# A change to a kernel

A Trainium2 kernel in raw Bass. Each change is traced through the code before it is run; then its result is given, and at the end why.

## The inputs

From the reference program:

~~~python
kernel_name = 'mk_macaron_d2_jaxref_r8_5f0de3'
~~~

The reference program's inputs, by name, type and shape:

~~~text
L0_attn_tokens: float32 [4, 512, 128]
L0_attn_norm_w: float32 [128]
L0_attn_Wq: float32 [128, 1024]
L0_attn_Wkv: float32 [128, 2048]
L0_attn_Wout: float32 [1024, 128]
L0_attn_Wg: float32 [128, 16]
L0_ffn_W1: float32 [512, 128]
L0_ffn_b1: float32 [512]
L0_ffn_W2: float32 [128, 512]
L0_ffn_b2: float32 [128]
L1_attn_ln_gamma: float32 [128]
L1_attn_ln_beta: float32 [128]
L1_attn_w_qkv: float32 [3072, 128]
L1_attn_w_out: float32 [128, 1024]
L1_attn_b_out: float32 [128]
L1_ffn_Wg: float32 [128, 8]
L1_ffn_bg: float32 [8]
L1_ffn_W1: float32 [8, 128, 512]
L1_ffn_W2: float32 [8, 512, 128]
L1_ffn_W3: float32 [8, 128, 512]
~~~

## The kernel

This version passes the check below. Parts that the changes do not touch are left out, as marked.

~~~python
import math
from contextlib import ExitStack
import concourse.bass as bass
from concourse import mybir
from concourse.bass import ds
F32 = mybir.dt.float32
F16 = mybir.dt.float16
BF16 = mybir.dt.bfloat16
I32 = mybir.dt.int32
U32 = mybir.dt.uint32
ALU = mybir.AluOpType
ACT = mybir.ActivationFunctionType
AX = mybir.AxisListType
PHASES = ("ffn", "attn0", "ffn", "moe", "attn1", "moe")
def macaron_block(nc: bass.Bass, ins, out, phases):
    tokens = ins["L0_attn_tokens"]
    NB, SEQ, D = tokens.shape
    P = 128
    TOK = NB * SEQ
    NT = TOK // P
    TPB = SEQ // P
    CH = 512
    NCH = TOK // CH
    TPC = CH // P
    INNER = ins["L0_attn_Wq"].shape[1]
    HEADS = ins["L0_attn_Wg"].shape[1]
    DH = INNER // HEADS
    PAIRS = HEADS // 2
    ITEMS = NB * PAIRS
    DFF = ins["L0_ffn_W1"].shape[0]
    FB = DFF // P
    EXPERTS, _, H = ins["L1_ffn_W1"].shape
    HB = H // P
    TOPK = 2
    ETILES = (TOPK * TOK + EXPERTS * (P - 1)) // P
    W_UP = 64.0
    LN_EPS = 1e-5
    RMS_EPS = 2.0 ** -23
    Q_UP = W_UP * DH ** -0.5
    EXP_LIFT = 4.0
    NEG = -1e30
    assert (P, CH, 2 * DH, TPC, TPB, HB) == (128, 512, 128, 4, 4, 4) and D == P
    ctx = ExitStack()
    with ctx:
        def sb(name, shape, dt):
            return ctx.enter_context(nc.sbuf_tensor(name, shape, dt))
        def sem(name):
            return ctx.enter_context(nc.semaphore(name))
        X = sb("X", [P, NT, D], F32)
        XN = sb("XN", [P, NT, D], F32)
        XTh = sb("XTh", [P, TOK], F16)
        XTl = sb("XTl", [P, TOK], F16)
        T32 = sb("T32", [P, CH], F32)
        ident = sb("ident", [P, P], F32)
        identh = sb("identh", [P, P], F16)
        identb = sb("identb", [P, P], BF16)
        mask_qk = sb("mask_qk", [P, CH], F32)
        mask_kq = sb("mask_kq", [P, P], BF16)
        ones32 = sb("ones32", [P, P], F32)
        onesh = sb("onesh", [P, P], F16)
        sel = sb("sel", [P, P], F16)
        before = sb("before", [P, P], F16)
        neghalf = sb("neghalf", [P, NT], F32)
        bst = sb("bst", [P, NT, 6], F32)
        mv = sb("mv", [P, NT, 2], F32)
        rstd = sb("rstd", [P, NT], F32)
        pw = sb("pw", [P, 4, NT], F32)
        b1c = sb("b1c", [P, FB], F32)
        b2h = sb("b2h", [P, D], F32)
        bout = sb("bout", [P, D], F32)
        normw = sb("normw", [P, 1], F32)
        gamma = sb("gamma", [P, 1], F32)
        beta = sb("beta", [P, 1], F32)
        bgate = sb("bgate", [P, EXPERTS], F32)
        F1 = sb("F1", [P, FB, P], F16)
        F2 = sb("F2", [P, FB, D], F16)
        fsm = sb("fsm", [P, 2, 4], F32)
        WQh = sb("WQh", [P, INNER], F16)
        WQl = sb("WQl", [P, INNER], F16)
# ... lines 80 to 101 left out
        ARENA = 19712
        GRING = 3
        arena = sb("arena", [P, ARENA], F32)
        used = [0]
        def carve(shape, dt):
            size = math.prod(shape)
            words = size if dt in (F32, I32, U32) else size // 2
            at = used[0]
            used[0] += words
            assert used[0] <= ARENA, used[0]
            v = arena[:, at:at + words]
            if dt != F32:
                v = v.bitcast(dt)
            names = "abcdef"[:len(shape)]
            if len(shape) > 1:
                v = v.rearrange(f"p ({' '.join(names)}) -> p {' '.join(names)}",
                                **{c: s for c, s in zip(names, shape)})
            return v
        h32 = carve([2, CH], F32)
        HH = carve([2, FB, CH], F16)
        HL = carve([2, FB, CH], F16)
        used[0] = 0
        RING = 4
        QKh = carve([RING, 2, CH], F16)
        QKl = carve([RING, 2, CH], F16)
        VH = carve([RING, TPB, 2, DH + 2], F16)
        VL = carve([RING, TPB, 2, DH], F16)
        PCOLS = 1280
        P32 = carve([2, PCOLS], F32)
        PH = carve([2, 2, PCOLS], F16)
        PL = carve([2, 2, PCOLS], F16)
        NM = carve([2, CH], F16)
        MX = carve([TPB, 2, DH], F16)
        O32 = carve([TPB, 2, DH], F32)
        OTh = carve([CH], F16)
        OTl = carve([CH], F16)
        osc = carve([2, 2, TPB], F32)
        masked = carve([2, CH], F32)
        MX_DONE = (0, 2, 6, 8)
        used[0] = 0
        XSs = carve([NT, TOPK, 2, D], F16)
        XSt = carve([ETILES, 2 * D], F16)
        Gy = XSs.rearrange("p a b c d -> p (a b c d)").bitcast(F32)
        used[0] = NT * TOPK * D + ETILES * D
        logits = carve([NT, EXPERTS], F32)
        top8 = carve([NT, 8], F32)
        idx8 = carve([NT, 8], U32)
        idxf = carve([TOPK, NT], F32)
        hot = carve([TOPK, NT, EXPERTS], F32)
        hoth = carve([NT, EXPERTS], F16)
        prod = carve([TOPK, NT, EXPERTS], F32)
        wts = carve([4, NT], F32)
        posf = carve([TOPK, NT], F32)
# ... lines 155 to 163 left out
        SA = carve([2, H], F32)
        G32 = carve([2, H], F32)
        GH = carve([GRING, HB, P], F16)
        GL = carve([GRING, HB, P], F16)
        YS = carve([2, D], F32)
        ps = ctx.enter_context(nc.psum_tensor("ps", [P, 8, CH], F32))
        x_sorted = nc.dram_tensor("x_sorted", (ETILES * P, 2 * D), F16).ap()
        y_sorted = nc.dram_tensor("y_sorted", (ETILES * P, D), F32).ap()
# ... lines 172 to 179 left out
        s_pool_step = sem("pool_step")
# ... lines 181 to 213 left out
        s_nm_ps = sem("nm_ps")
        s_nm_sb = sem("nm_sb")
        s_st_ps = sem("st_ps")
        s_ex_p = sem("ex_p")
# ... lines 218 to 246 left out
        def stored(m, parity):
            return m * ((ETILES + 1 - parity) // 2)
        def stepper(eng, chain):
            n = [0]
            def step(ins):
                n[0] += 1
                ins.then_inc(chain, 1)
                eng.wait_ge(chain, n[0])
            return step
        plan = []
        seen = {"norm": 0, "ffn": 0, "attn": 0, "moe": 0}
# ... lines 258 to 284 left out
        NPIECE = len(pieces)
        def stage_as(i):
            src, cols = pieces[i][0], pieces[i][1]
            s = stage[:, i % 2, 0:cols]
            if len(src.shape) == 3:
                return s.rearrange("p (a b) -> p a b", a=src.shape[1])
            if len(src.shape) == 4:
                return s.rearrange("p (a b c) -> p a b c", a=src.shape[1], b=src.shape[2])
            return s
        LAGS = (0, 1, 2, 3, 4)
        def items(t):
            return tuple(t - lag if 0 <= t - lag < ITEMS else None for lag in LAGS)
        def seq_of(j):
            return j // PAIRS
        def run_items(body):
            for t in range(ITEMS + LAGS[-1]):
                body(t)
        MAX_UNITS = (((3, 0),), ((2, 0), (0, 3 * P)), ((1, 0),))
        EXP_UNITS = (((0, 0),), ((1, 0), (3, 3 * P)), ((2, 0),))
        UNIT_AT = (0, CH, 2 * CH)
        UNIT_W = (CH, CH, 2 * P)
        KEY_AT = {k: UNIT_AT[u] + at for u, unit in enumerate(EXP_UNITS) for k, at in unit}
        TLAGS = (0, 1, 3)
        def run_tiles(m, stages):
            for t in range(ETILES + TLAGS[-1]):
                for f, lag in zip(stages, TLAGS):
                    if f is not None and 0 <= t - lag < ETILES:
                        f(t - lag, ETILES * m + t - lag)
        def second_weights(i):
            bank = ps[:, 4 + i % 2, :]
            if i < 6:
                h_, l_, up = ((WQh, WQl, Q_UP), (WKh, WKl, W_UP), (WVh, WVl, W_UP))[i // 2]
                c = CH * (i % 2)
                return h_[:, c:c + CH], l_[:, c:c + CH], bank, up
            c = 4 * (i - 6)
            return WOh[:, c:c + 4], WOl[:, c:c + 4], bank.rearrange("p (c n) -> p c n", c=4), W_UP
# ... lines 321 to 349 left out
                    sp.wait_ge(s_xs_sent, 16 * TOPK * NT * (m + 1))
                    sp.wait_ge(s_zero_in, 16)
                    sp.dma_start(XSt, x_sorted.rearrange("(t p) d -> p t d", p=P)).then_inc(s_xs_in, 16)
                    base = ETILES * m
                    for t in range(ETILES):
                        sp.wait_ge(s_y_sb, base + t + 1)
                        sp.dma_start(y_sorted[t * P:(t + 1) * P, :], YS[:, t % 2, :]).then_inc(s_y_out[t % 2], 16)
            sp.wait_ge(s_x_done, len(plan))
            sp.dma_start(out.rearrange("b (t p) d -> p (b t) d", p=P), X[:]).then_inc(s_out_done, 16)
            sp.wait_ge(s_out_done, 16)
        @block.gpsimd
        def _(pool):
            g = nc.gpsimd
            step = stepper(pool, s_pool_step)
            g.memset(ones32[:], 1.0)
            g.memset(onesh[:], 1.0)
            step(g.memset(sel[:], 0.0))
            step(g.memset(sel[0:1], 1.0))
            step(g.memset(sel[DH:DH + 1], 1.0))
            g.memset(neghalf[:], -0.5)
            g.memset(mask_qk[:], 0.0)
            step(g.memset(mask_kq[:], 0.0))
            g.affine_select(out=ident[:], in_=ones32[:], pattern=[[-1, P]], compare_op=ALU.is_equal, fill=0.0,
                            base=0, channel_multiplier=1)
            g.affine_select(out=before[:], in_=onesh[:], pattern=[[1, P]], compare_op=ALU.is_gt, fill=0.0,
                            base=0, channel_multiplier=-1)
            g.affine_select(out=mask_qk[:, CH - P:CH], in_=mask_qk[:, CH - P:CH], pattern=[[-1, P]],
                            compare_op=ALU.is_ge, fill=NEG, base=0, channel_multiplier=1)
            step(g.affine_select(out=mask_kq[:], in_=mask_kq[:], pattern=[[1, P]], compare_op=ALU.is_ge, fill=NEG,
                                 base=0, channel_multiplier=-1))
            g.tensor_copy(identh[:], ident[:])
            g.iota(iota_e[:], pattern=[[0, NT], [1, EXPERTS]], base=0, channel_multiplier=0,
                   allow_small_or_imprecise_dtypes=True)
            g.iota(iota_t[:], pattern=[[1, ETILES], [0, EXPERTS]], base=0, channel_multiplier=0,
                   allow_small_or_imprecise_dtypes=True)
            step(g.memset(upto[:], 1.0))
            g.affine_select(out=upto[:], in_=upto[:], pattern=[[1, EXPERTS], [-1, EXPERTS]], compare_op=ALU.is_ge,
                            fill=0.0, base=0, channel_multiplier=0)
            step(g.tensor_copy(identb[:], ident[:]))
            pool.wait_ge(s_small_in, 16 * 7)
            step(g.tensor_scalar(b2h[:], b2h[:], 0.5, None, ALU.mult))
            g.tensor_scalar(small[:, 4:5], b2h[:, 0:1], 0.0, None, ALU.mult).then_inc(s_const_pool, 1)
            if "moe" in phases:
                zeros = XTh[:, 0:2 * D]
                step(g.memset(zeros, 0.0))
                g.dma_start(x_sorted.rearrange("(t p) d -> p t d", p=P),
                            zeros.unsqueeze(1).broadcast_to([P, ETILES, 2 * D])).then_inc(s_zero_in, 16)
                pool.wait_ge(s_zero_in, 16)
            def norm(n, twice_normed):
                pool.wait_ge(s_ln_mv, n + 1)
                var = mv[:, :, 1]
                step(g.tensor_scalar(pw[:, 0, :], var, LN_EPS, None, ALU.add))
                if twice_normed is None:
                    g.tensor_tensor(rstd[:], pw[:, 0, :], neghalf[:], ALU.pow).then_inc(s_ln_rstd, 1)
                    return
                step(g.tensor_tensor(pw[:, 1, :], pw[:, 0, :], neghalf[:], ALU.pow))
                step(g.tensor_tensor(pw[:, 2, :], pw[:, 1, :], pw[:, 1, :], ALU.mult))
                step(g.tensor_tensor(pw[:, 3, :], pw[:, 2, :], var, ALU.mult))
                step(g.tensor_scalar(pw[:, 3, :], pw[:, 3, :], twice_normed, None, ALU.add))
                step(g.tensor_tensor(pw[:, 2, :], pw[:, 3, :], neghalf[:], ALU.pow))
                g.tensor_tensor(rstd[:], pw[:, 1, :], pw[:, 2, :], ALU.mult).then_inc(s_ln_rstd, 1)
            based = [0]
            def add_to_x(row, n):
                pool.wait_ge(s_ln_xn, NCH * (n + 1))
                g.tensor_tensor(X[:], X[:], row.unsqueeze(1).broadcast_to([P, NT, D]), ALU.add
                                ).then_inc(s_x_based, 1)
                based[0] += 1
                pool.wait_ge(s_x_based, based[0])
            def ffn(n, f):
                add_to_x(b2h[:], n)
                for u in range(NCH * FB):
                    c = u // FB
                    pool.wait_ge(s_h_relu, NCH * FB * f + u + 1)
                    if c >= 2:
                        pool.wait_ge(s_dn_ps, NCH * f + c - 1)
                    g.tensor_copy(HH[:, c % 2, u % FB, :], h32[:, u % 2, :]).then_inc(s_h_hi, 1)
            def attention(n, a, second):
                if second:
                    add_to_x(bout[:], n)
                pool.wait_ge(s_ln_lo, NCH * (n + 1))
                base = a * ITEMS
                g.memset(MX, 0.0)
                g.memset(VH, 1.0).then_inc(s_att_set, 1)
                def body(t):
                    p, m, s, v, o = items(t)
                    if s is None:
                        return
                    j = base + s
                    b = s & 1
                    for u in range(3):
                        cols = slice(UNIT_AT[u], UNIT_AT[u] + UNIT_W[u])
                        if u == 0:
                            pool.wait_ge(s_ph_act, j + 1)
                        else:
                            pool.wait_ge(s_ex_p, 3 * j + u + 1)
                            g.tensor_copy(PH[:, b, :, cols], P32[:, :, cols]).then_inc(s_ph_pool, 1)
                            pool.wait_ge(s_ph_pool, 2 * j + u)
                        g.tensor_tensor(PL[:, b, :, cols], P32[:, :, cols], PH[:, b, :, cols], ALU.subtract
                                        ).then_inc(s_pl, 1)
                run_items(body)
            def moe(n, m):
                for j in range(TOPK):
                    for t in range(NT):
                        if j == 0 and t == 0:
                            pool.wait_ge(s_r_pos, m + 1)
                            pool.wait_ge(s_zero_in, 16)
# ... lines 456 to 476 left out
        def _(act):
            a_ = nc.scalar
            for i, (src, cols, view, hi, lo, up) in enumerate(pieces):
                act.wait_ge(s_w_in[i % 2], 16 * (i // 2 + 1))
                a_.activation(hi, view(stage[:, i % 2, 0:cols]), ACT.Copy, scale=up).then_inc(s_w_hi, 1)
            def norm(n, mode):
                for c in range(NCH):
                    act.wait_ge(s_ln_tp, NCH * n + c + 1)
                    o = XTh[:, c * CH:(c + 1) * CH]
                    if mode == "plain":
                        ins_ = a_.activation(o, ps[:, c % 2, :], ACT.Copy)
                    elif mode == "scaled":
                        ins_ = a_.activation(o, ps[:, c % 2, :], ACT.Copy, scale=normw[:])
                    else:
                        ins_ = a_.activation(o, ps[:, c % 2, :], ACT.Identity, scale=gamma[:], bias=beta[:])
                    ins_.then_inc(s_ln_hi, 1)
            def ffn(n, f):
                for u in range(NCH * FB):
                    act.wait_ge(s_up_ps, NCH * FB * f + u + 1)
                    if u >= 2:
                        act.wait_ge(s_h_lo, NCH * FB * f + u - 1)
                    a_.activation(h32[:, u % 2, :], ps[:, 2 + u % 2, :], ACT.Relu,
                                  bias=b1c[:, u % FB:u % FB + 1]).then_inc(s_h_relu, 1)
            def attention(n, a, second):
                base = a * ITEMS
                if second:
                    for i in range(8):
                        act.wait_ge(s_w_tp, i + 1)
                        hi, lo, src, up = second_weights(i)
                        a_.activation(hi, src, ACT.Copy, scale=up).then_inc(s_w_hi, 1)
                else:
                    act.wait_ge(s_g_ps, 1)
                    a_.activation(gates[:].rearrange("p a b -> p (a b)"), ps[:, 2, 0:NT * HEADS], ACT.Exp,
                                  scale=-1.0 / W_UP).then_inc(s_g_exp, 1)
                act.wait_ge(s_att_set, a + 1)
                def body(t):
                    p, m, s, v, o = items(t)
                    def exps(u):
                        j = base + s
                        act.wait_ge(s_st_ps, 3 * j + u + 1)
                        if s >= 1:
                            act.wait_ge(s_pl, 3 * j - 3 + u + 1)
                        a_.activation(P32[:, :, UNIT_AT[u]:UNIT_AT[u] + UNIT_W[u]], ps[:, 4:6, 0:UNIT_W[u]], ACT.Exp
                                      ).then_inc(s_ex_p, 1)
                    def p_high():
                        j = base + s
                        act.wait_ge(s_ex_p, 3 * j + 1)
                        if s >= 2:
                            act.wait_ge(s_av_ps, j - 1)
                        a_.activation(PH[:, s & 1, :, 0:CH], P32[:, :, 0:CH], ACT.Copy).then_inc(s_ph_act, 1)
                    def qk_high():
                        j = base + p
                        act.wait_ge(s_qk_ps, j + 1)
                        if p >= RING:
                            act.wait_ge(s_st_ps, 3 * (j - RING) + 3)
                        a_.activation(QKh[:, p % RING], ps[:, 0:2, :], ACT.Copy, scale=1.0 / W_UP).then_inc(s_qk_hi, 1)
                    def turned_high():
                        j = base + o
                        act.wait_ge(s_ot_ps, j + 1)
                        if o >= 1:
                            act.wait_ge(s_op_ps, j)
                        a_.activation(OTh, ps[:, 7, :], ACT.Copy).then_inc(s_oth_sb, 1)
                    def v_high():
                        j = base + p
                        act.wait_ge(s_v_ps, j + 1)
                        if p >= RING:
                            act.wait_ge(s_av_ps, j - RING + 1)
                        a_.activation(VH[:, p % RING, :, :, 0:DH],
                                      ps[:, 0, :].rearrange("p (a b c) -> p a b c", a=TPB, b=2), ACT.Copy,
                                      scale=1.0 / W_UP).then_inc(s_v_hi, 1)
                    def minus_max():
                        j = base + m
                        act.wait_ge(s_nm_ps, j + 1)
                        if m >= 2:
                            act.wait_ge(s_st_ps, 3 * (j - 2) + 3)
                        a_.activation(NM[:, m & 1], ps[:, 2, :], ACT.Copy, scale=-1.0, bias=EXP_LIFT
                                      ).then_inc(s_nm_sb, 1)
                    if s is not None:
                        exps(0)
                    if p is not None:
                        qk_high()
                    if o is not None:
                        turned_high()
                    if s is not None:
                        exps(1)
                        p_high()
                    if p is not None:
                        v_high()
                    if s is not None:
                        exps(2)
                    if m is not None:
                        minus_max()
                run_items(body)
            def moe(n, m):
                act.wait_ge(s_r_exp, 2 * m + 1)
                a_.activation(wts[:, 1, :], wts[:, 0, :], ACT.Exp).then_inc(s_r_exp, 1)
                def transposed(t, w):
                    act.wait_ge(s_t_ps, w + 1)
                    if t >= 2:
                        act.wait_ge(s_ab_ps, w - 1)
                    a_.activation(XTt[:, t % 2], ps[:, 0, 0:2 * P].rearrange("p (a b) -> p a b", a=2), ACT.Copy
                                  ).then_inc(s_t_sb, 1)
                def gate(t, w):
                    act.wait_ge(s_ab_ps, w + 1)
                    if t >= 2:
                        act.wait_ge(s_g32_rdy, w - 1)
                    a_.activation(SA[:, t % 2, :], ps[:, 1 + t % 2, :], ACT.Silu, scale=1.0 / W_UP).then_inc(s_a_sb, 1)
                run_tiles(m, (transposed, gate, None))
            for ph, n in plan:
# ... lines 586 to 593 left out
        def _(dve):
            v_ = nc.vector
            step = stepper(dve, s_dve_step)
            if "ffn" in phases:
# ... lines 598 to 602 left out
                for k in range(2):
                    step(v_.tensor_scalar(fsm[:, k, 1:2], ps[:, 0, k:k + 1], 1.0 / (DFF * D), 1e-5, ALU.mult, ALU.add))
                    step(v_.tensor_scalar(fsm[:, k, 2:3], fsm[:, k, 1:2], 0.5, None, ALU.mult))
                    step(v_.tensor_scalar(fsm[:, k, 3:4], fsm[:, k, 1:2], -0.5, None, ALU.mult))
                    w = XN[:, FB * k:FB * (k + 1), :]
                    low = XN[:, 2 * FB + FB * k:2 * FB + FB * (k + 1), :]
# ... lines 609 to 614 left out
            for i, (src, cols, view, hi, lo, up) in enumerate(pieces):
                dve.wait_ge(s_w_hi, i + 1)
                v_.scalar_tensor_tensor(lo, view(stage[:, i % 2, 0:cols]), up, hi, ALU.mult, ALU.subtract
                                        ).then_inc(s_w_lo, 1)
            def norm(n, mode):
# ... lines 620 to 630 left out
                for t in range(NT):
                    ins_ = v_.tensor_scalar(XN[:, t, :], X[:, t, :], mv[:, t, 0:1], rstd[:, t:t + 1],
                                            ALU.subtract, ALU.mult)
                    if t % TPC == TPC - 1:
                        ins_.then_inc(s_ln_xn, 1)
                for c in range(NCH):
                    dve.wait_ge(s_ln_hi, NCH * n + c + 1)
                    h = XTh[:, c * CH:(c + 1) * CH]
                    l = XTl[:, c * CH:(c + 1) * CH]
                    src = ps[:, c % 2, :]
                    if mode == "plain":
                        ins_ = v_.tensor_tensor(l, src, h, ALU.subtract)
                    elif mode == "scaled":
                        ins_ = v_.scalar_tensor_tensor(l, src, normw[:], h, ALU.mult, ALU.subtract)
                    else:
                        if c:
                            dve.wait_ge(s_ln_lo, NCH * n + c)
                        step(v_.tensor_scalar(T32[:], src, gamma[:], beta[:], ALU.mult, ALU.add))
                        ins_ = v_.tensor_tensor(l, T32[:], h, ALU.subtract)
                    ins_.then_inc(s_ln_lo, 1)
            def ffn(n, f, np_):
                def x_add(c):
                    dve.wait_ge(s_dn_ps, NCH * f + c + 1)
                    xs = X[:, TPC * c:TPC * (c + 1), :]
                    ins_ = v_.scalar_tensor_tensor(xs, ps[:, 4 + c % 2, :].rearrange("p (t d) -> p t d", t=TPC), 0.5,
                                                   xs, ALU.mult, ALU.add)
                    ins_.then_inc(s_x_att, 1)
# ... lines 658 to 666 left out
            def attention(n, a, second, xa, np_, fb):
                base = a * ITEMS
                if second:
                    dve.wait_ge(s_x_based, np_)
                    for i in range(8):
                        dve.wait_ge(s_w_hi, NPIECE + i + 1)
                        hi, lo, src, up = second_weights(i)
                        v_.scalar_tensor_tensor(lo, src, up, hi, ALU.mult, ALU.subtract).then_inc(s_w_lo, 1)
                else:
                    dve.wait_ge(s_g_exp, 1)
                    step(v_.tensor_scalar(gates[:], gates[:], 1.0, None, ALU.add))
                dve.wait_ge(s_att_set, a + 1)
                def body(t):
                    p, m, s, v, o = items(t)
                    def maxima(u):
# ... lines 682 to 686 left out
                        for i, at in MAX_UNITS[u]:
                            w = P * (i + 1)
                            for x in range(2):
                                n_ += 1
                                if n_ >= 3:
                                    dve.wait_ge(s_mx_red, n_ - 2)
                                v_.tensor_tensor_reduce(masked[:, x, 0:w], ps[:, 2 + x, at:at + w],
                                                        mask_qk[:, CH - w:CH], 1.0, NEG, ALU.add, ALU.max,
                                                        accum_out=MX[:, i, x, 0:1]).then_inc(s_mx_red, 1)
                    def qk_low():
                        j, r = base + p, p % RING
                        dve.wait_ge(s_qk_hi, j + 1)
                        v_.scalar_tensor_tensor(QKl[:, r], ps[:, 0:2, :], 1.0 / W_UP, QKh[:, r], ALU.mult, ALU.subtract
                                                ).then_inc(s_qk_lo, 1)
                    def turned_low():
                        dve.wait_ge(s_oth_sb, base + o + 1)
                        v_.tensor_tensor(OTl, ps[:, 7, :], OTh, ALU.subtract).then_inc(s_otl_sb, 1)
                    def v_low():
                        r = p % RING
                        dve.wait_ge(s_v_hi, base + p + 1)
                        v_.scalar_tensor_tensor(VL[:, r].rearrange("p a b c -> p (a b) c"),
                                                ps[:, 0, :].rearrange("p (a c) -> p a c", a=2 * TPB), 1.0 / W_UP,
                                                VH[:, r].rearrange("p a b c -> p (a b) c")[:, :, 0:DH],
                                                ALU.mult, ALU.subtract
                                                ).then_inc(s_v_lo, 1)
                    def evacuate():
# ... lines 713 to 716 left out
                        if not second:
                            q = seq_of(v) * TPB
                            h = (v % PAIRS) * 2
                            v_.tensor_tensor(osc[:, 0], den, gates[:, q:q + TPB, h:h + 2].rearrange("p a x -> p x a"),
                                             ALU.mult).then_inc(s_o_f, 1)
                            dve.wait_ge(s_o_f, fb + 2 * v + 1)
                            den = osc[:, 0]
# ... lines 724 to 730 left out
                    def add_out():
                        dve.wait_ge(s_op_ps, base + o + 1)
                        dve.wait_ge(s_x_att, xa + o)
                        q = seq_of(o) * TPB
                        xs = X[:, q:q + TPB, :]
                        v_.scalar_tensor_tensor(xs, ps[:, 1, :].rearrange("p (t d) -> p t d", t=TPB), 1.0 / W_UP, xs,
                                                ALU.mult, ALU.add).then_inc(s_x_att, 1)
                    if m is not None:
                        maxima(0)
# ... lines 740 to 753 left out
            def moe(n, m):
# ... lines 755 to 822 left out
                def result(t, w):
                    k = t % 2
                    dve.wait_ge(s_y_ps, w + 1)
                    if t >= 2:
                        dve.wait_ge(s_y_out[k], (t // 2) * 16 + 16 * stored(m, k))
                    v_.tensor_scalar(YS[:, k, :], ps[:, 5 + k, 0:D], 0.5 / W_UP, None, ALU.mult).then_inc(s_y_sb, 1)
                run_tiles(m, (None, product, result))
                dve.wait_ge(s_xs_sent, 16 * TOPK * NT * (m + 1))
# ... lines 831 to 856 left out
        def _(pe):
            mm = nc.tensor.matmul
            pe.wait_ge(s_const_pool, 1)
            if "ffn" in phases:
# ... lines 861 to 864 left out
                for k in range(2):
                    pe.wait_ge(s_f_tern, k + 1)
                    for c in range(FB):
                        ins_ = nc.tensor.transpose(ps[:, 1 + k, c * P:(c + 1) * P], XN[:, FB * k + c, :], ident[:])
                    ins_.then_inc(s_f_tp, 1)
                pe.wait_ge(s_f_got, 2)
            def norm(n):
                for c in range(NCH):
                    pe.wait_ge(s_ln_xn, NCH * n + c + 1)
                    if c >= 2:
                        pe.wait_ge(s_ln_lo, NCH * n + c - 1)
                    for i in range(TPC):
                        ins_ = nc.tensor.transpose(ps[:, c % 2, i * P:(i + 1) * P], XN[:, TPC * c + i, :], ident[:])
                    ins_.then_inc(s_ln_tp, 1)
            def split_mm(dst, sh, sl, mh, ml, inc=None):
                mm(dst, sh, mh, start=True, stop=False)
                mm(dst, sh, ml, start=False, stop=False)
                ins_ = mm(dst, sl, mh, start=False, stop=True)
                if inc is not None:
                    ins_.then_inc(inc, 1)
                return ins_
            def ffn(n, f):
                def down(c):
                    pe.wait_ge(s_h_lo, NCH * FB * f + FB * (c + 1))
                    for i in range(TPC):
                        for k in range(FB):
                            for part in (HH, HL):
                                ins_ = mm(ps[:, 4 + c % 2, i * D:(i + 1) * D], part[:, c % 2, k, i * P:(i + 1) * P],
                                          F2[:, k, :], start=(k == 0 and part is HH), stop=(k == FB - 1 and part is HL))
                    ins_.then_inc(s_dn_ps, 1)
                for c in range(NCH):
                    pe.wait_ge(s_ln_lo, NCH * n + c + 1)
                    for k in range(FB):
                        u = FB * c + k
                        if u >= 2:
                            pe.wait_ge(s_h_relu, NCH * FB * f + u - 1)
                        mm(ps[:, 2 + u % 2, :], F1[:, k, :], XTh[:, c * CH:(c + 1) * CH], start=True, stop=False)
                        mm(ps[:, 2 + u % 2, :], F1[:, k, :], XTl[:, c * CH:(c + 1) * CH], start=False, stop=True
                           ).then_inc(s_up_ps, 1)
                    if c >= 1:
                        down(c - 1)
                down(NCH - 1)
            def attention(n, a, second, xa):
                base = a * ITEMS
                pe.wait_ge(s_ln_lo, NCH * (n + 1))
                if second:
                    for i in range(8):
# ... lines 912 to 918 left out
                        for b in range(4):
# ... lines 920 to 924 left out
                            else:
                                src = stage[:, 0, (c - 24) * P:(c - 23) * P]
                            ins_ = nc.tensor.transpose(ps[:, 4 + i % 2, b * P:(b + 1) * P], src, ident[:])
                        ins_.then_inc(s_w_tp, 1)
                    pe.wait_ge(s_w_lo, NPIECE + 8)
                else:
                    pe.wait_ge(s_w_lo, NPIECE)
                    for t in range(NT):
                        tok = slice(t * P, (t + 1) * P)
                        split_mm(ps[:, 2, t * HEADS:(t + 1) * HEADS], XTh[:, tok], XTl[:, tok], WGh[:], WGl[:],
                                 s_g_ps if t == NT - 1 else None)
                    pe.wait_ge(s_g_exp, 1)
                pe.wait_ge(s_att_set, a + 1)
                def body(t):
                    p, m, s, v, o = items(t)
                    def project_qk():
                        j = base + p
                        if p >= 1:
                            pe.wait_ge(s_v_lo, j)
                        if p >= LAGS[-1] + 1:
                            pe.wait_ge(s_x_att, xa + p - LAGS[-1])
                        hp = slice((p % PAIRS) * P, (p % PAIRS + 1) * P)
                        seq = slice(seq_of(p) * SEQ, (seq_of(p) + 1) * SEQ)
                        split_mm(ps[:, 0, :], WQh[:, hp], WQl[:, hp], XTh[:, seq], XTl[:, seq])
                        split_mm(ps[:, 1, :], WKh[:, hp], WKl[:, hp], XTh[:, seq], XTl[:, seq], s_qk_ps)
                    def project_v():
                        pe.wait_ge(s_qk_lo, base + p + 1)
                        hp = slice((p % PAIRS) * P, (p % PAIRS + 1) * P)
                        for i in range(TPB):
                            k = seq_of(p) * SEQ + i * P
                            tok = slice(k, k + P)
                            split_mm(ps[:, 0, i * P:(i + 1) * P], XTh[:, tok], XTl[:, tok], WVh[:, hp], WVl[:, hp],
                                     s_v_ps if i == TPB - 1 else None)
                    def maxima(u):
                        j, r = base + m, m % RING
                        if u == 0:
                            pe.wait_ge(s_qk_hi, j + 1)
                            if m >= 1:
                                pe.wait_ge(s_nm_sb, j)
                        else:
                            pe.wait_ge(s_mx_red, 8 * j + MX_DONE[u])
                        for n_, (i, at) in enumerate(MAX_UNITS[u]):
                            for x in range(2):
                                rows = slice(x * DH, (x + 1) * DH)
                                ins_ = mm(ps[:, 2 + x, at:at + (i + 1) * P], QKh[rows, r, 0, i * P:(i + 1) * P],
                                          QKh[rows, r, 1, 0:(i + 1) * P], start=(n_ == 0),
                                          stop=(n_ == len(MAX_UNITS[u]) - 1))
                        ins_.then_inc(s_mx_ps, 1)
                    def max_rows():
                        pe.wait_ge(s_mx_red, 8 * (base + m) + 8)
                        for i in range(TPB):
                            ins_ = mm(ps[:, 2, i * P:(i + 1) * P], MX[:, i].rearrange("p x d -> p (x d)"), identh[:],
                                      start=True, stop=True)
                        ins_.then_inc(s_nm_ps, 1)
                    def scores(u):
                        j, r = base + s, s % RING
                        if u == 0:
                            pe.wait_ge(s_nm_sb, j + 1)
                            pe.wait_ge(s_qk_lo, j + 1)
                        if u or s >= 1:
                            pe.wait_ge(s_ex_p, 3 * j + u)
                        for n_, (k, at) in enumerate(EXP_UNITS[u]):
                            w = SEQ - k * P
                            blk = slice(k * P, (k + 1) * P)
                            for part in range(4):
                                for x in range(2):
                                    rows = slice(x * DH, (x + 1) * DH)
                                    if part == 3:
                                        keys, queries = sel[rows], NM[rows, s & 1, k * P:SEQ]
                                    else:
                                        keys = (QKl if part == 1 else QKh)[rows, r, 1, blk]
                                        queries = (QKl if part == 2 else QKh)[rows, r, 0, k * P:SEQ]
                                    mm(ps[:, 4 + x, at:at + w], keys, queries, start=(n_ == 0 and part == 0),
                                       stop=False)
                    def score_masks(u):
                        for n_, (k, at) in enumerate(EXP_UNITS[u]):
                            for x in range(2):
                                ins_ = mm(ps[:, 4 + x, at:at + P], identb[:], mask_kq[:], start=False,
                                          stop=(n_ == len(EXP_UNITS[u]) - 1))
                        ins_.then_inc(s_st_ps, 1)
                    def outputs(x):
                        j, r, b = base + v, v % RING, v & 1
                        if x == 0:
                            pe.wait_ge(s_pl, 3 * j + 3)
                            if v >= 1:
                                pe.wait_ge(s_o_ev, j)
                        elif v >= 1:
                            pe.wait_ge(s_otl_sb, j)
                        for i in range(TPB):
                            c = i * (DH + 1)
                            for k in range(i + 1):
                                at = KEY_AT[k] + (i - k) * P
                                ph_, pl_ = PH[:, b, x, at:at + P], PL[:, b, x, at:at + P]
                                mm(ps[:, 6 + x, c:c + DH + 1], ph_, VH[:, r, k, x, 0:DH + 1], start=(k == 0), stop=False)
                                mm(ps[:, 6 + x, c:c + DH], ph_, VL[:, r, k, x, :], start=False, stop=False)
                                ins_ = mm(ps[:, 6 + x, c:c + DH + 1], pl_, VH[:, r, k, x, 0:DH + 1], start=False,
                                          stop=(k == i))
                        if x == 1:
                            ins_.then_inc(s_av_ps, 1)
                    def turn_outputs():
                        pe.wait_ge(s_o_ev, base + o + 1)
                        for i in range(TPB):
                            ins_ = nc.tensor.transpose(ps[:, 7, i * P:(i + 1) * P],
                                                       O32[:, i].rearrange("p x d -> p (x d)"), ident[:])
                        ins_.then_inc(s_ot_ps, 1)
                    def project_out():
                        pe.wait_ge(s_otl_sb, base + o + 1)
                        if p is not None:
                            pe.wait_ge(s_qk_lo, base + p + 1)
                        elif o >= 1:
                            pe.wait_ge(s_x_att, xa + o)
                        for i in range(TPB):
                            blk = slice(i * P, (i + 1) * P)
                            split_mm(ps[:, 1, i * D:(i + 1) * D], OTh[:, blk], OTl[:, blk],
                                     WOh[:, o % PAIRS], WOl[:, o % PAIRS], s_op_ps if i == TPB - 1 else None)
                    if s is not None:
                        scores(0)
# ... lines 1042 to 1072 left out
            def moe(n, m):
                pe.wait_ge(s_ln_lo, NCH * (n + 1))
                pe.wait_ge(s_w_lo, NPIECE)
                for t in range(NT):
                    tok = slice(t * P, (t + 1) * P)
                    split_mm(ps[:, 2, t * EXPERTS:(t + 1) * EXPERTS], XTh[:, tok], XTl[:, tok], RGh[:], RGl[:],
                             s_r_ps if t == NT - 1 else None)
                pe.wait_ge(s_r_hot, 2 * m + 1)
                mm(ps[:, 3, 0:NT * EXPERTS], before[:], hoth.rearrange("p t e -> p (t e)"), start=True, stop=False)
                for t in range(NT - 1):
                    mm(ps[:, 3, (t + 1) * EXPERTS:NT * EXPERTS].rearrange("p (t e) -> p t e", e=EXPERTS), onesh[:],
                       hoth[:, t, :].unsqueeze(1).broadcast_to([P, NT - 1 - t, EXPERTS]), start=False,
                       stop=(t == NT - 2))
                for t in range(NT):
                    ins_ = mm(ps[:, 4, 0:EXPERTS], onesh[:], hoth[:, t, :], start=(t == 0), stop=(t == NT - 1))
                ins_.then_inc(s_r_rank, 1)
                pe.wait_ge(s_r_hot, 2 * m + 2)
                pe.wait_ge(s_xs_in, 16 * (m + 1))
                offsets = []
                def load_offsets(t):
                    _, at = nc.values_load_multi_w_load_instructions(
                        tile_ei[0:1, t:min(t + 8, ETILES)], engines=(mybir.EngineType.PE,), min_val=0,
                        max_val=(EXPERTS - 1) * H,
                        skip_runtime_bounds_check_because="VectorE clamps the expert to the last one before it scales")
                    offsets.extend(at)
                load_offsets(0)
                def turned(t, w):
                    if t >= 1:
                        pe.wait_ge(s_t_sb, w)
                    for part in range(2):
                        ins_ = mm(ps[:, 0, part * P:(part + 1) * P], XSt[:, t, part * D:(part + 1) * D], identh[:],
                                  start=True, stop=True)
                    ins_.then_inc(s_t_ps, 1)
# ... lines 1106 to 1143 left out
def kernel(**inputs):
# ... lines 1145 to 1150 left out
    for name, a in inputs.items():
        a = _np.ascontiguousarray(a)
        arrays[f"in_{name}"] = a
        args[name] = nc.dram_tensor(f"in_{name}", a.shape, _mybir.dt.from_np(a.dtype), kind="ExternalInput").ap()
    shape = inputs["L0_attn_tokens"].shape
    out = nc.dram_tensor("out_x", shape, _mybir.dt.float32, kind="ExternalOutput").ap()
# ... lines 1157 to 1159 left out
~~~

## The check

Each version is built for the chip and then run in the instruction-level simulator with its race detector on. The run must end, and the outputs must be finite and agree with the reference within bounds. A version can fail by a data race, a semaphore race, a deadlock, NaN or inf, wrong values, a read of memory that it has not written, or a refusal by the build. The simulator fills memory that was never written with NaN and refuses most reads of bytes that still belong to an earlier tile.

## Change 1, to the kernel above

~~~diff
--- before.py
+++ after.py
@@ -39,6 +39,7 @@
     Q_UP = W_UP * DH ** -0.5
     EXP_LIFT = 4.0
     NEG = -1e30
+    MASK_UP = 60000.0
     assert (P, CH, 2 * DH, TPC, TPB, HB) == (128, 512, 128, 4, 4, 4) and D == P
     ctx = ExitStack()
     with ctx:
@@ -53,9 +54,9 @@
         T32 = sb("T32", [P, CH], F32)
         ident = sb("ident", [P, P], F32)
         identh = sb("identh", [P, P], F16)
-        identb = sb("identb", [P, P], BF16)
         mask_qk = sb("mask_qk", [P, CH], F32)
-        mask_kq = sb("mask_kq", [P, P], BF16)
+        mask_rows = sb("mask_rows", [P, 2, P], F16)
+        mask_keys = sb("mask_keys", [P, 2, P], F16)
         ones32 = sb("ones32", [P, P], F32)
         onesh = sb("onesh", [P, P], F16)
         sel = sb("sel", [P, P], F16)
@@ -130,7 +131,7 @@
         P32 = carve([2, PCOLS], F32)
         PH = carve([2, 2, PCOLS], F16)
         PL = carve([2, 2, PCOLS], F16)
-        NM = carve([2, CH], F16)
+        NM = carve([2, 2, CH], F16)
         MX = carve([TPB, 2, DH], F16)
         O32 = carve([TPB, 2, DH], F32)
         OTh = carve([CH], F16)
@@ -368,16 +369,25 @@
             step(g.memset(sel[DH:DH + 1], 1.0))
             g.memset(neghalf[:], -0.5)
             g.memset(mask_qk[:], 0.0)
-            step(g.memset(mask_kq[:], 0.0))
+            step(g.memset(mask_rows[:], 0.0))
             g.affine_select(out=ident[:], in_=ones32[:], pattern=[[-1, P]], compare_op=ALU.is_equal, fill=0.0,
                             base=0, channel_multiplier=1)
             g.affine_select(out=before[:], in_=onesh[:], pattern=[[1, P]], compare_op=ALU.is_gt, fill=0.0,
                             base=0, channel_multiplier=-1)
-            g.affine_select(out=mask_qk[:, CH - P:CH], in_=mask_qk[:, CH - P:CH], pattern=[[-1, P]],
-                            compare_op=ALU.is_ge, fill=NEG, base=0, channel_multiplier=1)
-            step(g.affine_select(out=mask_kq[:], in_=mask_kq[:], pattern=[[1, P]], compare_op=ALU.is_ge, fill=NEG,
-                                 base=0, channel_multiplier=-1))
-            g.tensor_copy(identh[:], ident[:])
+            step(g.affine_select(out=mask_qk[:, CH - P:CH], in_=mask_qk[:, CH - P:CH], pattern=[[-1, P]],
+                                 compare_op=ALU.is_ge, fill=NEG, base=0, channel_multiplier=1))
+            step(g.tensor_copy(identh[:], ident[:]))
+            g.affine_select(out=mask_rows[:, 0, :], in_=mask_rows[:, 0, :], pattern=[[1, P]], compare_op=ALU.is_ge,
+                            fill=-MASK_UP, base=0, channel_multiplier=-1)
+            step(g.affine_select(out=mask_rows[0:DH, 1, :], in_=mask_rows[0:DH, 1, :], pattern=[[1, P]],
+                                 compare_op=ALU.is_ge, fill=-MASK_UP, base=-1, channel_multiplier=-1))
+            step(g.tensor_copy(mask_rows[DH:P, 1, :], mask_rows[DH:P, 0, :]))
+            g.tensor_scalar(mask_keys[:, 0, :], identh[:], MASK_UP, None, ALU.mult)
+            step(g.tensor_scalar(mask_keys[DH:P, 1, :], identh[DH:P, :], MASK_UP, None, ALU.mult))
+            step(g.tensor_scalar(mask_keys[0:DH, 1, 0:1], identh[0:DH, 0:1], 0.0, None, ALU.mult))
+            step(g.tensor_scalar(mask_keys[0:DH, 1, 1:P], identh[0:DH, 0:P - 1], MASK_UP, None, ALU.mult))
+            step(g.memset(mask_keys[0:1, 0, :], 1.0))
+            step(g.memset(mask_keys[DH:DH + 1, 1, :], 1.0))
             g.iota(iota_e[:], pattern=[[0, NT], [1, EXPERTS]], base=0, channel_multiplier=0,
                    allow_small_or_imprecise_dtypes=True)
             g.iota(iota_t[:], pattern=[[1, ETILES], [0, EXPERTS]], base=0, channel_multiplier=0,
@@ -385,7 +395,6 @@
             step(g.memset(upto[:], 1.0))
             g.affine_select(out=upto[:], in_=upto[:], pattern=[[1, EXPERTS], [-1, EXPERTS]], compare_op=ALU.is_ge,
                             fill=0.0, base=0, channel_multiplier=0)
-            step(g.tensor_copy(identb[:], ident[:]))
             pool.wait_ge(s_small_in, 16 * 7)
             step(g.tensor_scalar(b2h[:], b2h[:], 0.5, None, ALU.mult))
             g.tensor_scalar(small[:, 4:5], b2h[:, 0:1], 0.0, None, ALU.mult).then_inc(s_const_pool, 1)
@@ -429,6 +438,9 @@
                 pool.wait_ge(s_ln_lo, NCH * (n + 1))
                 base = a * ITEMS
                 g.memset(MX, 0.0)
+                for i in range(TPB):
+                    for b in range(2):
+                        g.tensor_copy(NM[:, :, b, i * P:(i + 1) * P], mask_rows[:])
                 g.memset(VH, 1.0).then_inc(s_att_set, 1)
                 def body(t):
                     p, m, s, v, o = items(t)
@@ -549,8 +561,10 @@
                         act.wait_ge(s_nm_ps, j + 1)
                         if m >= 2:
                             act.wait_ge(s_st_ps, 3 * (j - 2) + 3)
-                        a_.activation(NM[:, m & 1], ps[:, 2, :], ACT.Copy, scale=-1.0, bias=EXP_LIFT
-                                      ).then_inc(s_nm_sb, 1)
+                        for x in range(2):
+                            row = slice(x * DH, x * DH + 1)
+                            a_.activation(NM[row, x, m & 1], ps[row, 2, :], ACT.Copy, scale=-1.0, bias=EXP_LIFT
+                                          ).then_inc(s_nm_sb, 1)
                     if s is not None:
                         exps(0)
                     if p is not None:
@@ -960,7 +974,7 @@
                         if u == 0:
                             pe.wait_ge(s_qk_hi, j + 1)
                             if m >= 1:
-                                pe.wait_ge(s_nm_sb, j)
+                                pe.wait_ge(s_nm_sb, 2 * j)
                         else:
                             pe.wait_ge(s_mx_red, 8 * j + MX_DONE[u])
                         for n_, (i, at) in enumerate(MAX_UNITS[u]):
@@ -979,7 +993,7 @@
                     def scores(u):
                         j, r = base + s, s % RING
                         if u == 0:
-                            pe.wait_ge(s_nm_sb, j + 1)
+                            pe.wait_ge(s_nm_sb, 2 * (j + 1))
                             pe.wait_ge(s_qk_lo, j + 1)
                         if u or s >= 1:
                             pe.wait_ge(s_ex_p, 3 * j + u)
@@ -987,19 +1001,24 @@
                             w = SEQ - k * P
                             blk = slice(k * P, (k + 1) * P)
                             for part in range(4):
+                                if part == 3 and w == P:
+                                    continue
                                 for x in range(2):
                                     rows = slice(x * DH, (x + 1) * DH)
+                                    first = at
                                     if part == 3:
-                                        keys, queries = sel[rows], NM[rows, s & 1, k * P:SEQ]
+                                        keys, queries = sel[rows], NM[rows, x, s & 1, (k + 1) * P:SEQ]
+                                        first = at + P
                                     else:
                                         keys = (QKl if part == 1 else QKh)[rows, r, 1, blk]
                                         queries = (QKl if part == 2 else QKh)[rows, r, 0, k * P:SEQ]
-                                    mm(ps[:, 4 + x, at:at + w], keys, queries, start=(n_ == 0 and part == 0),
+                                    mm(ps[:, 4 + x, first:at + w], keys, queries, start=(n_ == 0 and part == 0),
                                        stop=False)
                     def score_masks(u):
                         for n_, (k, at) in enumerate(EXP_UNITS[u]):
                             for x in range(2):
-                                ins_ = mm(ps[:, 4 + x, at:at + P], identb[:], mask_kq[:], start=False,
+                                ins_ = mm(ps[:, 4 + x, at:at + P], mask_keys[:, x, :],
+                                          NM[:, x, (base + s) & 1, k * P:(k + 1) * P], start=False,
                                           stop=(n_ == len(EXP_UNITS[u]) - 1))
                         ins_.then_inc(s_st_ps, 1)
                     def outputs(x):
~~~

### Trace

1. Hunks in order.
- `MASK_UP = 60000.0` is added.
- `identb` and `mask_kq` (BF16) go; `mask_rows` and `mask_keys`, [P, 2, P] F16, come.
- `NM` becomes [2, 2, CH] (head, slot, query); later carves shift.
- Pool setup builds both masks; `s_pool_step` steps move.
- The stepped `identb` copy is removed.
- Pool `attention`: eight copies of `mask_rows` into `NM` before `s_att_set`.
- ACT `minus_max`: two one-row activations from bank 2, two increments of `s_nm_sb`.
- PE `maxima(0)` waits `s_nm_sb >= 2*j`; `scores(0)` waits `2*(j+1)`.
- `scores` part 3 skips the diagonal block in banks 4/5; `score_masks` multiplies `mask_keys` by `NM`.

2. Arena, in words, with DH = 64 from the assert: QKh 2048, QKl 2048, VH 1056, VL 1024, P32 2560, PH 2560, PL 2560 (13856 so far), NM 1024, MX 256, O32 512, OTh 256, OTl 256, osc 16, masked 1024. Total 17200, under 19712. Outside the arena, 512 B per partition go and 1024 B come; the SBUF total cannot be formed, as lines 80 to 101 are left out.

3. Range. 60000 is below the F16 maximum 65504. The product -3.6e9 arises in the matmul, which the Trainium skill's "TensorE: Matmul & The Clock Gate" gives as FP32 accumulation into PSUM, so it stays finite and Exp takes it to 0.

4. Pool setup order: is any new read ahead of its write? Three new writes carry no step of their own.
- `ident` is followed by `step(g.affine_select(out=mask_qk...))` before the `identh` copy.
- `mask_rows[:, 0, :]` is followed by the stepped select on `mask_rows[0:DH, 1, :]` before the copy that reads `mask_rows[DH:P, 0, :]`.
- `mask_keys[:, 0, :]` is followed by three steps before `memset(mask_keys[0:1, 0, :], 1.0)`.

The Trainium skill's "GPSIMD Engine Reference" warns that consecutive Pool instructions are no barrier between cores. It also states that a core starts instruction N+1 after finishing its share of N, and that completion needs all eight cores, idle ones included. The wait on the later instruction therefore covers the earlier one. The in-place selects come after `step(g.memset(mask_rows[:], 0.0))`.

5. Removed `step(g.tensor_copy(identb...))`. It covered the iotas and the `upto` select. `step(g.tensor_scalar(b2h...))` still follows them, ahead of the `s_const_pool` increment. No printed line still names `identb` or `mask_kq`.

6. Operands. All setup operands are SBUF. Start partitions are 0 or 64, equal for input and output. `mask_keys[0:DH, 1, 1:P]` starts 2 bytes in, a multiple of the F16 element size, and matches `identh[0:DH, 0:P-1]` at [64, 127]. Coverage of `mask_keys[:, 1]`: rows 64..127 in full, rows 0..63 as column 0 plus columns 1..127. `mask_rows` is memset whole. Nothing stays unwritten.

7. Mask arithmetic: out[key, q] = sum over r of mask_keys[r, x, key] · NM[r, x, slot, q].
- x = 0. Row 0 of the keys is ones, and NM row 0 holds 4 − max. Row r ≥ 1 is 60000 at key r, and `mask_rows[r, 0, q]` is 0 where q − r ≥ 0, else −60000. Key 5, q 3 gives 4 − max − 3.6e9; key 5, q 5 gives 4 − max. Key 0 has no mask row and is never masked in a causal block.
- x = 1. Row 64 is ones. Rows 65..127 serve keys 65..127 with the copied mask. Row r in 0..63 has 60000 at key r+1 (`identh[r, r]` shifted one column), and `base=-1` keeps q − r − 1 ≥ 0. Key 64 uses row 63 and is masked for q < 64. Key 1 uses row 0 and is masked at q = 0.

The masked set equals that of the old `mask_kq`, which kept q − key ≥ 0.

8. NM fill. `NM[:, :, b, i*P:(i+1)*P]` is [P, 2, 128], the shape of `mask_rows[:]`; i = 0..3 and b = 0..1 cover all 1024 words. Are the copies complete before use? They precede `g.memset(VH, 1.0).then_inc(s_att_set, 1)`, and ACT and PE both wait `s_att_set >= a+1`; step 4's ordering applies. The copies start after `pool.wait_ge(s_ln_lo, NCH*(n+1))`. Words 13856..14879 lie beyond the ffn carves (1024 + 1024·FB words, 5120 at FB = 4, the most that bank-wide transposes allow). The chain from the moe phase's last arena access to that norm lies partly in left-out lines of moe and norm, so it is not traced.

9. `minus_max`. `max_rows` puts `MX[:, i]` as (x d) on output partitions, so the maxima sit in rows 0 and 64 of bank 2; `row` is 0:1 and 64:65, the rows read. The write goes to `NM[0, 0, slot]` and `NM[64, 1, slot]`, the rows that meet the ones in step 7. Reuse: m = 2 rewrites slot 0 after `s_st_ps >= 3`, the increment on the last `score_masks` matmul of item 0, which is also the last reader. For m = 0, 1 `s_att_set` orders the write after Pool's fill.

10. `s_nm_sb` counts. After item j the value is 2(j+1). `scores(0)` waits 2, 4, …, 2(j+1): both rows are written. `maxima(0)` for j = 1 waits 2, so both ACT reads of bank 2 for item 0 end before PE writes it again, with no bank collision. In the second attention, m = 1 has j = ITEMS+1 and waits 2·ITEMS+2, reached by item ITEMS. Only ACT increments it. The order of PE calls in lines 1042 to 1072 is left out and untouched; each wait names the same producer item as before, so no new cycle forms.

11. Slot index. ACT writes `m & 1` and part 3 reads `s & 1`, but `score_masks` reads `(base + s) & 1`. Do they differ for a = 1? `second_weights` takes two 512-column halves of WQ and two groups of four from WO, so INNER = 1024, HEADS = 16, PAIRS = 8. ITEMS = 8·NB is even and the parities agree.

12. Part 3 columns.
- k = 0: bank columns 128:512, NM 128:512.
- k = 1: w = 384, columns 128:384, NM 256:512.
- k = 3: w = 128, skipped; `score_masks` at 384:512 adds NM 384:512.
- k = 2: columns 128:256, NM 384:512.

Widths match and each column receives 4 − max once. `sel` is zero on the other rows, where NM holds finite values, so they add 0.

13. PSUM bits. By the Trainium skill's "PSUM — Partial Sum Buffer", the first-flagged matmul clears the bank's bits, and later ones overwrite where clear and add where set. `start` stays at n_ = 0, part 0. The k = 3 block's part 0 overwrites 384:512; part 3 and `score_masks` land only on columns that part 0 has set. Row tile 0:64 writes bank 4 only, and row tile 64:128 bank 5 only. Both operands of the mask matmul are F16 on 128 partitions.

14. Weighing. No certain fault is found. The riskiest new access is `score_masks` reading all 128 rows of `NM`, written by two engines. `pe.wait_ge(s_att_set, a + 1)` and `pe.wait_ge(s_nm_sb, 2 * (j + 1))` close it. Remaining possibilities are an arena overlap with moe in untraced lines and the extra 512 B of SBUF. The version is expected to pass.

Verdict before the run: it passes the check (chance of passing: 85 in 100).

### Result

The version failed with a data race.

~~~text
RaceCondition: Serialization hazard (Pool instruction with Q7 core 4 reading SBUF partitions 64-79 then Pool instruction with Q7 core 0 reading SBUF partitions 64-79): the earlier instruction is Pool instruction #21 and engine Pool is only synchronized with Pool instructions through #20 when the current instruction issues; two Q7 cores both reading, or both writing, the same 16 SBUF partitions at the same time can corrupt data and hang the Pool engine (seen on trn2 hardware). Make the Pool engine wait for the earlier instruction's completion before it issues the current one.
Earlier instruction:
I-285 :  PL TensorScalarPtr wait:S[pool_step]>=8 out=[dt.float16@mask_keys_set:[[256, 128], [1, 128]]] in=[dt.float16@identh_set:[[128, 128], [1, 128]], 60000] op0=AluOpType.mult reverse0=False op1=AluOpType.bypass reverse1=False apply_transpose=False is_tensor_scalar_addr=False is_scalar_tensor_tensor=False is_tensor_tensor_scan=False negate_second_output=False 
Current instruction:
I-286 :  PL TensorScalarPtr out=[dt.float16@mask_keys_set+16512:[[256, 64], [1, 128]]] in=[dt.float16@identh_set+8192:[[128, 64], [1, 128]], 60000] op0=AluOpType.mult reverse0=False op1=AluOpType.bypass reverse1=False apply_transpose=False is_tensor_scalar_addr=False is_scalar_tensor_tensor=False is_tensor_tensor_scan=False negate_second_output=False  update:S[pool_step]++1
~~~

## Trying a fix

The message pairs I-285, the scaling of `identh[:]` into `mask_keys[:, 0, :]` over 128 partitions, with I-286, the same scaling for `mask_keys[DH:P, 1, :]`. Pool cores are counted from an operand's start partition, so core 4 serves partitions 64-79 in I-285 and core 0 serves them in I-286. The first line, added by the change, has no `step`: I-286 issues with Pool known complete only through #20, while I-285 is #21. The step on I-286 comes after both have run. Different columns of `mask_keys` do not help, as both instructions read, and both write, the same partitions. A completion wait is needed between them, and a step on the first line supplies it. Every other printed change of start partition in the Pool setup already has a stepped instruction before it, so no second place needs mending.

~~~diff
--- before.py
+++ after.py
@@ -383,5 +383,5 @@
                                  compare_op=ALU.is_ge, fill=-MASK_UP, base=-1, channel_multiplier=-1))
             step(g.tensor_copy(mask_rows[DH:P, 1, :], mask_rows[DH:P, 0, :]))
-            g.tensor_scalar(mask_keys[:, 0, :], identh[:], MASK_UP, None, ALU.mult)
+            step(g.tensor_scalar(mask_keys[:, 0, :], identh[:], MASK_UP, None, ALU.mult))
             step(g.tensor_scalar(mask_keys[DH:P, 1, :], identh[DH:P, :], MASK_UP, None, ALU.mult))
             step(g.tensor_scalar(mask_keys[0:DH, 1, 0:1], identh[0:DH, 0:1], 0.0, None, ALU.mult))
~~~

The new step makes Pool wait for the 128-partition scaling before the one that starts at partition 64, so both the shared reads and the shared writes are ordered. `stepper` counts its own increments, so later waits follow by themselves, and no space is added. The eight `NM` copies all start at partition 0. What remains is a fault hidden behind this early stop, in the arena shift, the two `s_nm_sb` increments or the mask values, whose recount shows none. Chance of passing: 88 in 100.

The patched version passed the check.

The run confirms the cause and the patch: the check passes with this one `step` added, though the patched version was not run on a chip. The patch cures the fault and gives up only the overlap of those two setup instructions. Every part of the change stays, and the printed code shows no other place to mend.

## Why change 1 failed

The deciding rule comes from the message: two Q7 cores must not both read, or both write, the same 16 partitions at once, and a core's partitions are counted from the start partition of the operand. Before the change one printed Pool instruction started at partition 64, `g.memset(sel[DH:DH + 1], 1.0)`, and the stepped `sel[:]` and `sel[0:1]` memsets ahead of it protected it. The message says that this can corrupt data and hang the Pool engine, as seen on trn2 hardware.

The trace in hindsight. Step 4 reached the line and closed it: "`mask_keys[:, 0, :]` is followed by three steps before `memset(mask_keys[0:1, 0, :], 1.0)`." The count is right, but the step asked only "is any new read ahead of its write?" and never compared the instruction with its direct neighbour. It assumed that two Pool instructions need no order when neither reads what the other writes, and that a partition keeps its core whatever the start partition.

Step 6 noted "Start partitions are 0 or 64" and did not ask which core then serves which partitions. Every other printed Pool instruction starting at `DH` follows a stepped one, so the exception could be seen in the code.

Step 4 also calls the `ident` write new; it stood before the change. Step 14 found no certain fault although this one was visible, and it ranked `score_masks` as the riskiest access, which the patched version leaves as it was and which passed. The sums of step 2 recount correctly.

To carry over. When a change adds or moves a GpSimd compute instruction, or removes a wait before one, compare the start partitions of its operands with those of every earlier, still unwaited GpSimd instruction. Where they differ, check whether two different cores would both read, or both write, the same 16 partitions. If they would, a completion wait or an explicit drain must stand between the two instructions, even where neither reads what the other writes.
